# A change to a kernel

A Trainium2 kernel in raw Bass. Each change is traced through the code before it is run; then its result is given, and at the end why.

## The inputs

From the reference program:

~~~python
kernel_name = 'mk_gnn_preln_d4_gnn_r8_56a604'
~~~

The reference program's inputs, by name, type and shape:

~~~text
x: float32 [384, 512]
src: int32 [12672]
dst: int32 [12672]
edge_attr_128: float32 [12672, 128]
edge_type_2: int32 [12672]
L0_gnn_Wq: float32 [512, 512]
L0_gnn_Wk: float32 [512, 512]
L0_gnn_Wv: float32 [512, 512]
L0_gnn_bq: float32 [512]
L0_gnn_bk: float32 [512]
L0_gnn_bv: float32 [512]
L1_gnn_basis1: float32 [30, 512, 512]
L1_gnn_att1: float32 [2, 30]
L1_gnn_gate_w1: float32 [2, 512, 1]
L1_gnn_root1: float32 [512, 512]
L1_gnn_bias1: float32 [512]
L1_gnn_basis2: float32 [30, 512, 512]
L1_gnn_att2: float32 [2, 30]
L1_gnn_gate_w2: float32 [2, 512, 1]
L1_gnn_root2: float32 [512, 512]
L1_gnn_bias2: float32 [512]
L2_gnn_W1: float32 [512, 1024]
L2_gnn_att_src1: float32 [8, 128]
L2_gnn_att_dst1: float32 [8, 128]
L2_gnn_b1: float32 [1024]
L2_gnn_W2: float32 [1024, 512]
L2_gnn_att_src2: float32 [8, 64]
L2_gnn_att_dst2: float32 [8, 64]
L2_gnn_b2: float32 [512]
L3_gnn_W1: float32 [512, 640]
L3_gnn_b1: float32 [512]
L3_gnn_W2: float32 [512, 512]
L3_gnn_b2: float32 [512]
L3_gnn_W_ih: float32 [1536, 512]
L3_gnn_W_hh: float32 [1536, 512]
L3_gnn_b_ih: float32 [1536]
L3_gnn_b_hh: float32 [1536]
L3_gnn_gamma: float32 [512]
L3_gnn_beta: float32 [512]
L3_gnn_run_mean: float32 [512]
L3_gnn_run_var: float32 [512]
~~~

## The kernel

This version passes the check below. Parts that the changes do not touch are left out, as marked.

~~~python
from contextlib import ExitStack
import concourse.bass as bass
import concourse.mybir as mybir
from concourse.alu_op_type import AluOpType as ALU
ACT = mybir.ActivationFunctionType
AX_X = mybir.AxisListType.X
F32 = mybir.dt.float32
F32R = mybir.dt.float32r
BF16 = mybir.dt.bfloat16
F16 = mybir.dt.float16
I32 = mybir.dt.int32
P = 128
N = 384
NT = N // P
F = 512
FC = F // P
E = 12672
ET = E // P
ED = 128
HEADS = 8
D0 = F // HEADS
BASES = 30
REL = 2
LN_EPS = 1e-5
BN_EPS = 1e-5
SLOPE = 0.2
FAR = -1e30
C1, C2 = 128, 64
ROWS = 4
KP = BASES * ROWS
HALF = F // 2
SLOT = 2048
PM = SLOT // F
PB = HALF // ROWS // PM
TB = PB // 4
PS, DS = 3, 4
DB = BASES // 2
EB = 3
SR, VR = 6, 8
NB = 6
BW = N // NB
SLACK = 400
KEY = 1024
LB = 9
WIN = 96
STEP = 32
PAD = 16
LAG = 3
LC = 3
def blocks_of(t):
    per = E // NB
    return [m for m in range(NB) if P * t - SLACK < per * (m + 1) and P * (t + 1) + SLACK > per * m]
VISITS = [(t, m) for t in range(ET) for m in blocks_of(t)]
FIRST = [min(v for v, (t, b) in enumerate(VISITS) if b == m) for m in range(NB)]
LAST = [max(v for v, (t, b) in enumerate(VISITS) if b == m) for m in range(NB)]
PLAIN = [sum(1 for u in range(v + 1) if u not in LAST) for v in range(len(VISITS))]
UPTO = [max(v for v, (u, b) in enumerate(VISITS) if u == t) + 1 for t in range(ET)]
def build(nc, a, out):
    with ExitStack() as ctx:
        def sb(name, shape, dt=F32):
            return ctx.enter_context(nc.sbuf_tensor(name, shape, dt))
        def sem(name):
            return ctx.enter_context(nc.semaphore(name))
        ps = ctx.enter_context(nc.psum_tensor("ps", [P, 8, 512], F32))
# ... lines 65 to 68 left out
        def w_rows(l, r, c):
            return w_mix[l][:, (r * FC + c) * F:(r * FC + c + 1) * F]
# ... lines 71 to 73 left out
        wqkv = node[:, 5888:6656].rearrange("p (c n) -> p c n", c=FC)
# ... lines 75 to 98 left out
        spread = sb("spread", [P, 2, 192])
        gw = sb("gw", [P, 2, FC, REL])
        bqk = sb("bqk", [D0, 2])
# ... lines 102 to 113 left out
        gate = sb("gate", [P, NT, REL])
        ga_w = [mixm[:, 18432:22528].rearrange("p (c n) -> p c n", c=FC),
                mixm[:, 0:4096].rearrange("p (c n) -> p c n", c=2 * FC)]
        ga_wT = [mixm[:, 14336:18432].rearrange("p (j n) -> p j n", j=HEADS),
                 mixm[:, 4096:8192].rearrange("p (j n) -> p j n", j=FC)]
        ga_b = mixm[:, 8192:9728]
        C = [C1, C2]
# ... lines 121 to 163 left out
        with nc.sbuf_tensor("early", [P, 1472], F32) as early:
# ... lines 165 to 172 left out
        with nc.sbuf_tensor("mats", [P, 4, NT, N], F32) as mats:
# ... lines 174 to 179 left out
        nodes_dram = nc.dram_tensor("nodes_scratch", (N, F), F32, kind="Internal").ap()
        ld_x, ld_edge, ld_l0, ld_mixc, ld_l1 = (sem(f"ld_{n}") for n in ("x", "edge", "l0", "mixc", "l1"))
        ld_wvm, ld_row0 = sem("ld_wvm"), sem("ld_row0")
        ld_sp = sem("ld_sp")
        ld_p = [sem(f"ld_p{k}") for k in range(PS)]
        ld_d = [sem(f"ld_d{k}") for k in range(DS)]
        out_sem = sem("out_sem")
# ... lines 187 to 232 left out
        x2_ok = sem("x2_ok")
        ld_ga = [sem("ld_ga0"), sem("ld_ga1")]
        ld_gaT = [sem("ld_gaT0"), sem("ld_gaT1")]
        ld_gaa = sem("ld_gaa")
# ... lines 237 to 298 left out
        def bank3(b, w):
            return bank[b][:, 0:NT * w].rearrange("p (t n) -> p t n", t=NT)
        def cols(t):
            return slice(t * P, (t + 1) * P)
        YB = [5, 0, 4, 5, 0, 4, 5, 0]
        OB = [1, 2, 3]
        def hx_banks(g):
            return ([0, 1, 2], 1) if g else ([0, 1, 2, 3, 6, 7], 2)
# ... lines 307 to 310 left out
        GB = [1, 2, 3, 1, 2, 3, 1, 2, 3]
        block = ctx.enter_context(nc.Block())
        @block.sync
        def _(sp):
            sp.dma_start(edge_i[:], a["edge"]).then_inc(ld_edge, 16)
            sp.dma_start(x[:], a["x"]).then_inc(ld_x, 16)
            sp.dma_start(wqkv, a["wqkv"]).then_inc(ld_l0, 16)
            sp.dma_start(bqk[:], a["bqk"]).then_inc(ld_l0, 16)
            sp.dma_start(spread[0:KP], a["spread"]).then_inc(ld_sp, 16)
            def load_p(b):
                if b >= PS:
                    sp.wait_ge(p_used, b - PS + 1)
                sp.dma_start(ring_p[0:KP, b % PS, :], a["basis_p"][b]).then_inc(ld_p[b % PS], 16)
            load_p(0)
            sp.dma_start(wvm, a["wvm"]).then_inc(ld_wvm, 16)
            for b in range(1, PS):
                load_p(b)
            sp.dma_start(ga_a[0][:], a["ga_a1"]).then_inc(ld_gaa, 16)
            sp.wait_ge(set_ok, 1)
            for e in range(2):
                sp.dma_start(ga_a[1][e * C2:(e + 1) * C2, e], a["ga_a2"][:, e]).then_inc(ld_gaa, 16)
            sp.dma_start(gw[:], a["gw"]).then_inc(ld_l1, 16)
            sp.dma_start(rows[:, 1:3], a["rows"][1:3].partition_broadcast(P)).then_inc(ld_l1, 16)
            for b in range(PS, 8):
                load_p(b)
            sp.dma_start(roots, a["roots"]).then_inc(ld_l1, 16)
            for b in range(8, 24):
                load_p(b)
            sp.dma_start(ga_w[0], a["ga_w1"]).then_inc(ld_ga[0], 16)
            sp.wait_ge(rg_mm, NT)
            sp.dma_start(ga_wT[0], a["ga_w1T"]).then_inc(ld_gaT[0], 16)
            for b in range(24, 2 * PB):
                load_p(b)
            sp.dma_start(w1b[:], a["w1b"]).then_inc(ld_l3, 16)
            sp.dma_start(bn[:], a["bn"]).then_inc(ld_l3, 16)
            sp.wait_ge(p_used, 2 * PB)
            sp.dma_start(ga_b, a["ga_b"].partition_broadcast(P)).then_inc(ld_gab, 16)
            sp.dma_start(b1, a["b1"].partition_broadcast(P)).then_inc(ld_l3, 16)
            sp.wait_ge(mix_done, 4 * BASES)
            sp.dma_start(ga_wT[1], a["ga_w2T"]).then_inc(ld_gaT[1], 16)
            sp.dma_start(ga_w[1], a["ga_w2"]).then_inc(ld_ga[1], 16)
            sp.wait_ge(rg_mm, 2 * NT)
            sp.dma_start(w1a, a["w1a"]).then_inc(ld_l3, 16)
# ... lines 354 to 362 left out
            def edges(i, first):
                for m in range(LB // LC):
                    if not first:
                        sp.wait_ge(sum_ok, i * LB + (LC * m - LB + LC))
                    at = bass.ds(i * (LB // LC) + m, 1)
                    sp.dma_start(ea[:, m:m + 1, :], a["edge_attr"][:, at, :]).then_inc(ld_ea[m], 16)
                    sp.dma_start(idx[:, m:m + 1, :], a["src_idx"][:, at, :]).then_inc(ld_ea[m], 16)
# ... lines 370 to 379 left out
        def _(pool):
            nc.gpsimd.iota(iota32[:], [[1, N]], base=0, channel_multiplier=0,
                           allow_small_or_imprecise_dtypes=True)
            nc.gpsimd.iota(keys, [[KEY, 2], [1, N]], base=0, channel_multiplier=0,
                           allow_small_or_imprecise_dtypes=True)
            for f, end in ((lo_f, 0), (hi_f, 1)):
                t = 0
                while t < ET:
                    edge = min(blocks_of(t)) if end == 0 else max(blocks_of(t)) + 1
                    u = t
                    while u < ET and edge == (min(blocks_of(u)) if end == 0 else max(blocks_of(u)) + 1):
                        u += 1
                    nc.gpsimd.memset(f[:, t:u], float(BW * edge))
                    t = u
            nc.gpsimd.iota(start_f[:], [[STEP, ET // LB], [0, LB]], base=-PAD, channel_multiplier=0,
                           allow_small_or_imprecise_dtypes=True)
            nc.gpsimd.iota(pidx[:], [[0, 1]], base=0, channel_multiplier=1,
                           allow_small_or_imprecise_dtypes=True).then_inc(consts, 1)
            def load_d(k):
                if k >= DS:
                    pool.wait_ge(mix_done, 4 * (k - DS) + 4)
                pool.dma_start(ring_d[:, k % DS, :], a["basis_d"][k]).then_inc(ld_d[k % DS], 16)
            pool.wait_ge(ld_x, 16)
            pool.dma_start(rows[:, 0], a["rows"][0].partition_broadcast(P)).then_inc(ld_row0, 16)
            pool.dma_start(mixc[:], a["mixc"].partition_broadcast(P)).then_inc(ld_mixc, 16)
            pool.wait_ge(ld_l0, 32)
            for k in range(2 * DB):
                load_d(k)
            for n in range(2 * HEADS):
                pool.wait_ge(exg_ok, n + 1)
                hd = n % HEADS
                nc.gpsimd.tensor_tensor(ex[:, hd % 3], ex[:, hd % 3], cnt, ALU.mult).then_inc(pg_ok, 1)
            nc.gpsimd.memset(pool_mark[:], 0.0).then_inc(marks, 1)
            pool.wait_ge(pn_st, 16)
            def mark(n):
                pool.wait_ge(marks, n)
                nc.gpsimd.tensor_tensor(pool_mark[:], pool_mark[:], pool_mark[:], ALU.add).then_inc(marks, 1)
            def gathers(i, first):
                n = 1 if first else i * (LB + LB // LC) + (1 - LB)
                for q in range(LB):
                    if q % LC == 0:
                        pool.wait_ge(ld_ea[q // LC], i * 32 + 32)
                        mark(n)
                        n = n + 1
                    if not first:
                        pool.wait_ge(lo_ok, i * LB + (q - LB + 1))
                        mark(n)
                        n = n + 1
                    nc.gpsimd.indirect_dma_start(
                        out=got[:, q, :], out_offset=None, in_=nodes_dram,
                        in_offset=bass.IndirectOffsetOnAxis(ap=idx[:, q // LC, q % LC:q % LC + 1], axis=0)
                    ).then_inc(ld_got[q], 16)
            gathers(0, True)
            with pool.Fori(1, ET // LB) as i:
                gathers(i, False)
        @block.scalar
        def _(act):
            def ln_act(s, before=None):
                act.wait_ge(ln_var, s + 1)
                nc.scalar.activation(lnv[:], ve[:], ACT.Ln).then_inc(s_step, 1)
                act.wait_ge(s_step, (s if before is None else before) + 1)
                nc.scalar.activation(y0[:], lnv[:], ACT.Exp, scale=-0.5).then_inc(ln_y, 1)
                act.wait_ge(ln_scale, s + 1)
                for t in range(NT):
                    nc.scalar.activation(h[:, t, :], x[:, t, :], ACT.Relu, bias=nbias[:, t:t + 1],
                                         scale=rstd[:, t:t + 1]).then_inc(h_ok, 1)
            def hT_act(s):
                for c in (1, 3):
                    act.wait_ge(hT_mm, FC * s + c + 1)
                    nc.scalar.copy(hT[:, c, :], bank[c][:, 0:N]).then_inc(hT_s, 1)
            def rows_out(n):
                act.wait_ge(p_used, TB * (n + 1))
                l, q = divmod(n, HALF // 64)
                for r in range(REL):
                    to = w_rows(l, r, q // 2)[64 * (q % 2):64 * (q % 2) + 64, :]
                    nc.scalar.copy(to, bank[6 + n % 2][64 * r:64 * r + 64, :]).then_inc(w_cp, 1)
            def relational_act(l):
                act.wait_ge(gate_mm, l + 1)
                nc.scalar.activation(gate[:], bank3(4, REL), ACT.Sigmoid).then_inc(gate_ok, 1)
                for g in range(REL * FC):
                    act.wait_ge(yT_mm, REL * FC * l + g + 1)
                    nc.scalar.copy(yT[:, g, :], bank[YB[g]][:, 0:N]).then_inc(yT_ok, 1)
            ln_act(0)
            hT_act(0)
            act.wait_ge(ld_l0, 32)
            for n, (t_, b) in enumerate(((qT, 0), (kT, 1))):
                act.wait_ge(l0_mm, n + 1)
                nc.scalar.activation(t_, bank[b][0:D0, 0:N], ACT.Identity,
                                     bias=bqk[:, n:n + 1]).then_inc(qk_ok, 1)
            act.wait_ge(l0_mm, 4)
            nc.scalar.activation(mean, bank[3][:, 0:F - D0], ACT.Identity, scale=1.0 / N).then_inc(mean_ok, 1)
            def block_out(m):
                act.wait_ge(blk_mm, m + 1)
                half = slice(BW * (m % 2), BW * (m % 2) + BW)
                for e, cT in enumerate((c1T, c0T)):
                    nc.scalar.copy(cT[half, m // 2, :], bank[4 + m % 2][BW * e:BW * (e + 1), 0:N]).then_inc(blk_cp, 1)
            rows_out(0)
            block_out(0)
            block_out(1)
            rows_out(1)
            block_out(2)
            block_out(3)
            block_out(4)
            rows_out(2)
            block_out(5)
            for t in range(NT):
                act.wait_ge(cnt_mm, t + 1)
                nc.scalar.copy(cnt[:, t, :], bank[t][:, 0:N]).then_inc(cnt_ok, 1)
            for t in range(NT):
                act.wait_ge(sc_ok, t + 1)
                nc.scalar.activation(att[:, t, :], att[:, t, :], ACT.Exp, bias=smax[:, t:t + 1],
                                     scale=float(D0) ** -0.5, accum_out=ssum[:, t:t + 1]).then_inc(ex_ok, 1)
            act.wait_ge(deg_mm, 1)
            nc.scalar.copy(deg_row[:], bank[5][:, 0:N]).then_inc(deg_ok, 1)
            ln_act(1)
            rows_out(3)
            hT_act(1)
            relational_act(0)
            rows_out(4)
            rows_out(5)
            hT_act(2)
            rows_out(6)
            relational_act(1)
            rows_out(7)
            act.wait_ge(set_ok, 1)
            for g in range(2):
# ... lines 506 to 523 left out
                def low(hd):
                    n = g * HEADS + hd
                    act.wait_ge(rb_mm, 2 * n + 2)
                    if n >= 3:
                        act.wait_ge(pv_mm, g * HEADS + max(hd - 2, 0))
                    for t in range(NT):
                        nc.scalar.activation(ex[:, hd % 3, t, :], bank[6 + hd % 2][:, 0:N], ACT.Identity,
                                             bias=as02[:, t, hd:hd + 1]).then_inc(low_ok, 1)
# ... lines 532 to 558 left out
            def window_out(i):
                act.wait_ge(scat, i * LB + LB)
                if not (isinstance(i, int) and i == 0):
                    act.wait_ge(z_used, i)
                nc.scalar.copy(zs, bank[7][0:WIN, :]).then_inc(z_ok, 1)
            def upper(i, first, width):
                for q in range(LB):
                    if width == WIN and q == 2 and not first:
                        window_out(i - 1)
                    act.wait_ge(sum_ok, i * LB + (q + 1))
                    if not (first and q < 3):
                        act.wait_ge(scat, i * LB + (q - 2))
                    nc.scalar.activation(m_hi[:, q % 3, :], got[:, q, :], ACT.Relu).then_inc(hi_ok, 1)
            def all_upper(width):
                upper(0, True, width)
                upper(1, False, width)
                with act.Fori(2, ET // LB) as i:
                    upper(i, False, width)
                if width == WIN:
                    window_out(ET // LB - 1)
# ... lines 579 to 589 left out
        def _(dve):
            steps = [0]
            def link(ins):
                steps[0] += 1
                ins.then_inc(v_step, 1)
                dve.wait_ge(v_step, steps[0])
            def ln_vec(s, fill=()):
                for t in range(NT):
                    ins = nc.vector.bn_stats(stats[:, t, :], x[:, t, :])
                link(ins)
                for t in range(NT):
                    ins = nc.vector.bn_aggr(mv[:, t, :], stats[:, t, :])
                link(ins)
                nc.vector.tensor_scalar(ve[:], mv[:, :, 1], LN_EPS, None, ALU.add).then_inc(ln_var, 1)
                for u in fill:
                    mix(u)
                dve.wait_ge(ln_y, s + 1)
                link(nc.vector.tensor_tensor(y1[:], y0[:], y0[:], ALU.mult))
                link(nc.vector.tensor_tensor(y1[:], y1[:], ve[:], ALU.mult))
                link(nc.vector.tensor_scalar(y1[:], y1[:], -0.5, 1.5, ALU.mult, ALU.add))
                link(nc.vector.tensor_tensor(rstd[:], y0[:], y1[:], ALU.mult))
                nc.vector.scalar_tensor_tensor(out=nbias[:], in0=mv[:, :, 0], scalar=-1.0, in1=rstd[:],
                                               op0=ALU.mult, op1=ALU.mult).then_inc(ln_scale, 1)
            def hT_vec(s):
                for c in (0, 2):
                    dve.wait_ge(hT_mm, FC * s + c + 1)
                    nc.vector.tensor_copy(hT[:, c, :], bank[c][:, 0:N]).then_inc(hT_v, 1)
            flat = mixc[:].rearrange("p l b r -> p (l b) r")
            def mix(u):
                layer, b = divmod(u, BASES)
                k = u // 2
                dve.wait_ge(ld_d[k % DS], 16 * (k // DS + 1))
                basis = ring_d[:, k % DS, (u % 2) * REL * F:(u % 2 + 1) * REL * F]
                for r in range(REL):
                    acc = w_mix[layer][:, (r * FC + 2) * F:(r * FC + 4) * F]
                    scale = flat[:, u:u + 1, r]
                    if b == 0:
                        nc.vector.tensor_scalar(acc, basis, scale, None, ALU.mult).then_inc(mix_done, 1)
                    else:
                        dve.wait_ge(mix_done, 2 * u + r - 1)
                        nc.vector.scalar_tensor_tensor(out=acc, in0=basis, scalar=scale, in1=acc,
                                                       op0=ALU.mult, op1=ALU.add).then_inc(mix_done, 1)
            def gated(l):
                dve.wait_ge(gate_ok, l + 1)
                for r in range(REL):
                    for t in range(NT):
                        nc.vector.tensor_scalar(gx[:, r, t, :], h[:, t, :], gate[:, t, r:r + 1], None,
                                                ALU.mult).then_inc(gx_ok, 1)
# ... lines 638 to 668 left out
            dve.wait_ge(ld_x, 16)
            ln_vec(0)
            dve.wait_ge(out_mm, 1)
            nc.vector.tensor_copy(outside_i[:], bank[5][:, 511:512]).then_inc(out_set, 1)
# ... lines 673 to 676 left out
            def make_s(k, at):
                nc.vector.tensor_scalar(oh_s[:, k, :], keys[:, 0, :], src_f[:, at], None, ALU.is_equal)
            def make_d(k, m, at):
                nc.vector.tensor_scalar(oh_d[:, k], keys[:, :, BW * m:BW * (m + 1)], v_f[:, at], None,
                                        ALU.is_equal).then_inc(oh_ok, 1)
            def visited(v):
                if v in LAST:
                    dve.wait_ge(blk_mm, LAST.index(v) + 1)
                else:
                    dve.wait_ge(oh_used, PLAIN[v])
# ... lines 687 to 694 left out
                        make_d(q, m, slice(q, q + 1))
                    with dve.Fori(1, ET // EB) as i:
                        for q in range(EB):
                            dve.wait_ge(oh_used, i * EB + (m * ET + q - EB + 1))
                            make_s(q, bass.ds(i * EB + q, 1))
                            make_d(q, m, bass.ds(i * EB + q, 1))
            with dve.Else():
                for v, (t, m) in enumerate(VISITS):
                    if m == blocks_of(t)[0]:
                        if t >= SR:
                            visited(UPTO[t - SR] - 1)
                        make_s(t % SR, slice(t, t + 1))
                    if v >= VR:
                        visited(v - VR)
                    make_d(v % VR, m, slice(t, t + 1))
            def both_types(k):
                dve.wait_ge(blk_cp, 4 * (k + 1))
                nc.vector.tensor_tensor(cntT[:, k, :], c0T[:, k, :], c1T[:, k, :], ALU.add).then_inc(cntT_ok, 1)
            both_types(0)
            both_types(1)
            dve.wait_ge(ld_row0, 16)
            dve.wait_ge(l0_mm, 3)
# ... lines 717 to 731 left out
                nc.vector.tensor_tensor(x[:, t, 0:F - D0], x[:, t, 0:F - D0], mean, ALU.add)
            for j in range(NT):
                dve.wait_ge(attT_mm, j + 1)
                nc.vector.tensor_copy(attT[:, j, :], bank[j][:, 0:N]).then_inc(attT_ok, 1)
            dve.wait_ge(ex_ok, NT)
            link(nc.vector.reciprocal(srec[:], ssum[:]))
            dve.wait_ge(ld_mixc, 16)
            mix(0)
            dve.wait_ge(o7_mm, 1)
            for t in range(NT):
                ins = nc.vector.scalar_tensor_tensor(out=x[:, t, F - D0:F], in0=bank3(4, D0)[:, t, :],
                                                     scalar=srec[:, t:t + 1], in1=x[:, t, F - D0:F],
                                                     op0=ALU.mult, op1=ALU.add)
            link(ins)
            ln_vec(1, (1,))
            mix(2)
            hT_vec(1)
            mix(3)
            gated(0)
            dve.wait_ge(ld_l1, 48)
            for t in range(NT):
                nc.vector.tensor_tensor(x[:, t, :], x[:, t, :], rows[:, 2, :], ALU.add)
            for u in range(4, 34):
                mix(u)
            for t in range(NT):
                dve.wait_ge(rg_mm, t + 1)
                link(nc.vector.tensor_tensor(h[:, t, :], bank[OB[t]], rows[:, 1, :], ALU.add))
                nc.vector.tensor_scalar(h[:, t, :], h[:, t, :], 0.0, None, ALU.max).then_inc(h2_ok, 1)
            mix(34)
            hT_vec(2)
            mix(35)
            gated(1)
            for u in range(36, 60):
                mix(u)
            dve.wait_ge(yT_mm, 2 * REL * FC)
            for t in range(NT):
# ... lines 768 to 775 left out
            dve.wait_ge(x2_ok, NT)
            ln_vec(2)
            hT_vec(3)
            def attention_vec(g):
# ... lines 780 to 810 left out
                def leaky(hd):
                    n = done + hd
                    dve.wait_ge(rb_mm, 2 * n + 1)
                    for t in range(NT):
                        dve.wait_ge(low_ok, NT * n + t + 1)
                        ins = nc.vector.scalar_tensor_tensor(
                            out=ex[:, hd % 3, t, :], in0=bank[4 + hd % 2][:, 0:N], scalar=acols[:, t, hd:hd + 1],
                            in1=ex[:, hd % 3, t, :], op0=ALU.add, op1=ALU.max)
                    ins.then_inc(lr_ok, 1)
# ... lines 820 to 855 left out
            link(ins)
            ln_vec(3)
            hT_vec(4)
            dve.wait_ge(bn_y, 1)
# ... lines 860 to 887 left out
            def lower(i, q):
                dve.wait_ge(hi_ok, i * LB + (q + 1))
                nc.vector.scalar_tensor_tensor(out=m_lo[:, q % 3, :], in0=got[:, q % LB, :], scalar=0.0,
                                               in1=m_hi[:, q % 3, :].bitcast(F32), op0=ALU.max,
                                               op1=ALU.subtract).then_inc(lo_ok, 1)
            def messages(i, first, width):
                d = dstw_f if width == WIN else dst_f
                for q in range(LB):
                    dve.wait_ge(ld_got[q], i * 16 + 16)
                    dve.wait_ge(pre_mm, i * LB + (q + 1))
                    nc.vector.tensor_tensor(got[:, q, :], got[:, q, :], bank[4 + q % 3], ALU.add).then_inc(sum_ok, 1)
                    if not (first and q < 3):
                        dve.wait_ge(scat, i * LB + (q - 2))
                    nc.vector.tensor_scalar(oh_r[:, q % 3, 0:width], iota32[:, 0:width],
                                            d[:, bass.ds(i * LB + q, 1)], None, ALU.is_equal)
                    if not (first and q < 1):
                        lower(i, q - 1)
            def all_messages(width):
                messages(0, True, width)
                with dve.Fori(1, ET // LB) as i:
                    messages(i, False, width)
# ... lines 909 to 939 left out
        def _(pe):
            def chain(o, pairs, first=True, last=True):
                for n, (l, r) in enumerate(pairs):
                    ins = nc.tensor.matmul(o, l, r, start=first and n == 0, stop=last and n == len(pairs) - 1)
                return ins
            def transpose_h():
                for c in range(FC):
                    for t in range(NT):
                        ins = nc.tensor.transpose(bank[c][:, cols(t)], h[:, t, cols(c)], ident[:])
                    ins.then_inc(hT_mm, 1)
            def attention_vectors(g):
                pe.wait_ge(ld_gaT[g], 16)
                if g == 0:
                    pe.wait_ge(ld_gaa, 48)
                    v = bank[4][:, 0:FC * 16].rearrange("p (c e n) -> p c e n", c=FC, e=2)
                    for c in range(FC):
                        for hd in range(HEADS):
                            ins = nc.tensor.matmul(v[:, c, :, hd], ga_wT[0][:, hd, cols(c)], ga_a[0][:, hd, :],
                                                   start=True, stop=True)
                else:
                    v = bank[5][:, 0:2 * FC * 16].rearrange("p (c e n) -> p c e n", c=2 * FC, e=2)
                    for c in range(2 * FC):
                        for j in range(FC):
                            ins = nc.tensor.matmul(v[:, c, :, 2 * j:2 * j + 2].rearrange("p s e -> p e s"),
                                                   ga_wT[1][:, j, cols(c)], ga_a[1][:, :, j, :],
                                                   start=True, stop=True)
                ins.then_inc(wa_mm, 1)
            def mix_rows(b):
                n = b // TB
                if b == 0:
                    pe.wait_ge(ld_sp, 16)
                if b % TB == 0 and n >= 2:
                    pe.wait_ge(w_cp, REL * (n - 1))
                pe.wait_ge(ld_p[b % PS], 16 * (b // PS + 1))
                for m in range(PM):
                    j = b % TB * PM + m
                    ins = nc.tensor.matmul(bank[6 + n % 2],
                                           spread[0:KP, b // PB, 60 - ROWS * j:188 - ROWS * j],
                                           ring_p[0:KP, b % PS, m * F:(m + 1) * F], start=j == 0, stop=j == 15)
                ins.then_inc(p_used, 1)
            def relational(l, fill):
                pe.wait_ge(hT_v, 2 * (l + 2))
                pe.wait_ge(hT_s, 2 * (l + 2))
                pe.wait_ge(ld_l1, 48)
                for t in range(NT):
                    ins = chain(bank3(4, REL)[:, t, :], [(hT[:, c, cols(t)], gw[:, l, c, :]) for c in range(FC)])
                ins.then_inc(gate_mm, 1)
                for t in range(NT):
                    chain(bank[OB[t]], [(hT[:, c, cols(t)], roots[:, l, c, :]) for c in range(FC)], last=False)
                pe.wait_ge(gx_ok, REL * NT * (l + 1))
                if l == 0:
                    pe.wait_ge(deg_ok, 1)
                for g in range(REL * FC):
                    r, c = divmod(g, FC)
                    cT = (c0T, c1T)[r]
                    if g >= 3:
                        pe.wait_ge(yT_ok, REL * FC * l + g - 2)
                    chain(bank[YB[g]][:, 0:N], [(gx[:, r, j, cols(c)], cT[:, j, :]) for j in range(NT)]
                          ).then_inc(yT_mm, 1)
                for b in fill:
                    mix_rows(b)
                pe.wait_ge(yT_ok, REL * FC * (l + 1))
                if l == 1:
                    attention_vectors(0)
                def products(c, last=False):
                    for t in range(NT):
                        ins = chain(bank[OB[t]], [(yT[:, r * FC + c, cols(t)], w_rows(l, r, c)) for r in range(REL)],
                                    first=False, last=last)
                        if last:
                            ins.then_inc(rg_mm, 1)
                for c in range(2):
                    pe.wait_ge(w_cp, REL * (4 * l + 2 * c + 2))
                    products(c)
                pe.wait_ge(mix_done, 2 * BASES * (l + 1))
                products(2)
                products(3, True)
            pe.wait_ge(ident_ok, 1)
            pe.wait_ge(out_cnt, 1)
            nc.tensor.matmul(bank[5][:, 511:512], ones[:], outside[:], start=True, stop=True).then_inc(out_mm, 1)
            pe.wait_ge(h_ok, NT)
            transpose_h()
            pe.wait_ge(hT_v, 2)
            pe.wait_ge(hT_s, 2)
            pe.wait_ge(ld_l0, 32)
            for n in range(2):
                chain(bank[n][0:D0, 0:N], [(wqkv[:, c, D0 * n:D0 * (n + 1)], hT[:, c, :]) for c in range(FC)]
                      ).then_inc(l0_mm, 1)
            for t in range(NT):
                ins = chain(bank3(2, D0)[:, t, :], [(hT[:, c, cols(t)], wqkv[:, c, 2 * D0:3 * D0])
                                                    for c in range(FC)])
            ins.then_inc(l0_mm, 1)
            mix_rows(0)
            pe.wait_ge(hsum_ok, 1)
            pe.wait_ge(ld_wvm, 16)
            chain(bank[3][:, 0:F - D0], [(hsum[:, c:c + 1].to_broadcast([P, P]), wvm[:, c, :])
                                         for c in range(FC)]).then_inc(l0_mm, 1)
            def zeros(banks, first):
                for b in banks:
                    ins = nc.tensor.matmul(bank[b], zero[:, 0:1].to_broadcast([P, P]),
                                           zero[:, 0:1].to_broadcast([P, 512]), start=first, stop=not first)
                return ins
            def count(s, k, m, first, last):
                for_s, for_d = oh_s[:, s, :], oh_d[:, k].rearrange("p e n -> p (e n)")
                return nc.tensor.matmul(bank[4 + m % 2][:, 0:N], for_d, for_s, start=first, stop=last)
            pe.wait_ge(out_set, 1)
            strays = pe.value_load(outside_i[0:1, 0:1])
            with pe.If(strays > 0):
                early_rows = {0: range(1, 4), 2: range(4, 8), 5: range(8, 12)}
                for m in range(NB):
                    for b in early_rows.get(m, ()):
                        mix_rows(b)
                    if m >= 2:
                        pe.wait_ge(blk_cp, 2 * (m - 1))
                    zeros([4 + m % 2], True)
                    with pe.Fori(0, ET // EB) as i:
                        for q in range(EB):
                            pe.wait_ge(oh_ok, i * EB + (m * ET + q + 1))
                            count(q, q, m, False, False).then_inc(oh_used, 1)
                    zeros([4 + m % 2], False).then_inc(blk_mm, 1)
            with pe.Else():
                mix_rows(1)
                mix_rows(2)
                for v, (t, m) in enumerate(VISITS):
                    if v == FIRST[m] and m >= 2:
                        pe.wait_ge(blk_cp, 2 * (m - 1))
                    pe.wait_ge(oh_ok, v + 1)
                    ins = count(t % SR, v % VR, m, v == FIRST[m], v == LAST[m])
                    ins.then_inc(blk_mm if v == LAST[m] else oh_used, 1)
                    if v + 1 == UPTO[t] and t % 10 == 9:
                        mix_rows(3 + t // 10)
            pe.wait_ge(qk_ok, 2)
            pe.wait_ge(mean_ok, 1)
            pe.wait_ge(v_ok, 1)
            for k in range(NT):
                pe.wait_ge(cntT_ok, k + 1)
                for t in range(NT):
                    ins = nc.tensor.transpose(bank[t][:, cols(k)], cntT[:, k, cols(t)], ident[:])
                    if k == NT - 1:
                        ins.then_inc(cnt_mm, 1)
                pe.wait_ge(blk_cp, (4, 10, 12)[k])
                nc.tensor.matmul(bank[3 + k][:, 0:N], qT[:, cols(k)], kT, start=True, stop=True).then_inc(sc_mm, 1)
            mix_rows(12)
            pe.wait_ge(cnt_ok, NT)
            pe.wait_ge(ex_ok, NT)
            for j in range(NT):
                for t in range(NT):
                    ins = nc.tensor.transpose(bank[j][:, cols(t)], att[:, t, cols(j)], ident[:])
                ins.then_inc(attT_mm, 1)
            mix_rows(13)
            pe.wait_ge(attT_ok, NT)
            for t in range(NT):
                ins = chain(bank3(4, D0)[:, t, :], [(attT[:, j, cols(t)], v7[:, j, :]) for j in range(NT)])
            ins.then_inc(o7_mm, 1)
            chain(bank[5][:, 0:N], [(ones[:], cnt[:, t, :]) for t in range(NT)]).then_inc(deg_mm, 1)
            for b in (14, 15, 16):
                mix_rows(b)
            pe.wait_ge(h_ok, 2 * NT)
            transpose_h()
            mix_rows(17)
            relational(0, range(18, 24))
            mix_rows(24)
            mix_rows(25)
            pe.wait_ge(h2_ok, NT)
            transpose_h()
            mix_rows(26)
            mix_rows(27)
            relational(1, range(28, 32))
            attention_vectors(1)
            def attention(g):
                nh, kc, inT = C[g], FC * (g + 1), (oT if g else hT)
                done = g * HEADS
                pe.wait_ge(wa_ok, 2)
                chain(bank[4][0:40, 0:N], [(wa[g][:, c, :], inT[:, c, :]) for c in range(kc)]).then_inc(aT_mm, 1)
                pe.wait_ge(aT_ok, 2 * g + 1)
                for t in range(NT):
                    ins = nc.tensor.transpose(bank3(5, 40)[:, t, :], aT[:, cols(t)], ident[0:40, 0:40])
                ins.then_inc(ac_mm, 1)
                pe.wait_ge(ld_ga[g], 16)
                banks, per = hx_banks(g)
                pe.wait_ge(aT_ok, 2 * g + 2)
                pe.wait_ge(aT_lo_ok, g + 1)
                steps = [(n, c) for n in range(len(banks)) for c in range(kc)]
                share = -(-len(steps) // HEADS)
                for hd in range(HEADS):
                    if hd == 1:
                        pe.wait_ge(ac_ok, g + 1)
                    if hd >= 2:
                        pe.wait_ge(far_ok, done + hd - 1)
                    chain(bank[4 + hd % 2][:, 0:N], [(pick[0:HEADS, hd:hd + 1].to_broadcast([HEADS, P]), s_)
                                                     for s_ in (aT_hi[:], aT_lo[:])]).then_inc(as_mm, 1)
                    for n, c in steps[hd * share:(hd + 1) * share]:
                        t, part = divmod(n, per)
                        ins = nc.tensor.matmul(bank[banks[n]], inT[:, c, cols(t)],
                                               ga_w[g][:, c, part * F:(part + 1) * F], start=c == 0, stop=c == kc - 1)
                        if c == kc - 1:
                            ins.then_inc(hx_mm, 1)
                pe.wait_ge(rc_ok, g + 1)
                for t in range(NT):
                    ins = nc.tensor.transpose(bank[4][0:64, cols(t)],
                                              rcols[:, t].rearrange("p e n -> p (e n)").bitcast(F32), ident[:])
                ins.then_inc(rT_mm, 1)
                pe.wait_ge(rT_ok, g + 1)
                pe.wait_ge(hx_ok, 2 * NT + g * NT)
                def row_terms(hd):
                    n = done + hd
                    if hd >= 2:
                        pe.wait_ge(lr_ok, n - 1)
                    for e in range(2):
                        both = slice(32 * e, 32 * e + 2 * HEADS)
                        nc.tensor.matmul(bank[4 + 2 * e + hd % 2][:, 0:N],
                                         pick[both, hd:hd + 1].to_broadcast([2 * HEADS, P]),
                                         rT[both, :], start=True, stop=True).then_inc(rb_mm, 1)
                row_terms(0)
                row_terms(1)
                for hd in range(HEADS):
                    n = done + hd
                    if hd + 2 < HEADS:
                        row_terms(hd + 2)
                    pe.wait_ge(pg_ok, n + 1)
                    if n >= 2:
                        pe.wait_ge(pv_used, n - 1)
                    o = bank3(hd % 2, nh + 1)
                    for j in range(NT):
                        ins = chain(o[:, j, :], [(ex[:, hd % 3, t, cols(j)], hx[g][:, t, hd, :])
                                                 for t in range(NT)])
                    ins.then_inc(pv_mm, 1)
# ... lines 1166 to 1200 left out
            def edge_part(i, q, first):
                if q % LC == 0:
                    pe.wait_ge(ld_ea[q // LC], i * 32 + 32)
                if not (first and q < 3):
                    pe.wait_ge(sum_ok, i * LB + (q - 2))
                nc.tensor.matmul(bank[4 + q % 3], ea[:, q // LC, cols(q % LC)], w1b[:], start=True, stop=True
                                 ).then_inc(pre_mm, 1)
            def scatter_all(i, q):
                pe.wait_ge(lo_ok, i * LB + (q + 1))
                for c in range(FC):
                    for m in (m_hi, m_lo):
                        ins = nc.tensor.matmul(bank[c][:, PAD:PAD + N], m[:, q % 3, cols(c)], oh_r[:, q % 3, :],
                                               start=False, stop=False)
                ins.then_inc(scat, 1)
            def scatter(i, q):
                if q == 0 and not (isinstance(i, int) and i == 0):
                    pe.wait_ge(z_ok, i)
                pe.wait_ge(lo_ok, i * LB + (q + 1))
                for m in (m_hi, m_lo):
                    ins = nc.tensor.matmul(bank[7][0:WIN, :], oh_r[:, q % 3, 0:WIN], m[:, q % 3, :],
                                           start=m is m_hi and q == 0, stop=m is m_lo and q % LB == LB - 1)
                ins.then_inc(scat, 1)
            def sums_all():
                for q in range(LB):
                    edge_part(0, q, True)
                    if q >= LAG:
                        scatter_all(0, q - LAG)
                with pe.Fori(1, ET // LB) as i:
                    for q in range(LB):
                        edge_part(i, q, False)
                        scatter_all(i, q - LAG)
                for q in range(LB - LAG, LB):
                    scatter_all(ET // LB - 1, q)
            def sums_windows():
                def add_window(i):
                    pe.wait_ge(z_ok, i + 1)
                    for c in range(FC):
                        ins = nc.tensor.matmul(bank[c][:, bass.ds(i * STEP, WIN)], zs[:, cols(c)],
                                               ident[0:WIN, 0:WIN], start=False, stop=False)
                    ins.then_inc(z_used, 1)
                def turn(i, first):
                    for q in range(LB):
                        edge_part(i, q, first)
                        if not (first and q < LAG):
                            scatter(i, q - LAG)
                        if q == 4 and not first:
                            add_window(i - 1)
                turn(0, True)
# ... lines 1249 to 1265 left out
            for t in range(NT):
                for e in range(3):
                    if t == 2 and e == 2:
                        pe.wait_ge(gs_v, 1)
                    chain(bank[(3 + 3 * t + e) % 8], [(mT[:, c, cols(t)], w_ih[:, c, e * F:(e + 1) * F])
                                                      for c in range(FC)]).then_inc(gi_mm, 1)
def kernel(**inputs):
# ... lines 1273 to 1275 left out
    def get(name):
        return np.asarray(inputs[name])
    def chunks(w):
        return w.reshape(-1, P, w.shape[1]).transpose(1, 0, 2)
    def by_rows(basis):
        return basis.reshape(BASES, PB, PM, ROWS, F).transpose(1, 3, 0, 2, 4).reshape(PB, KP, SLOT)
    def by_pairs(basis):
        return basis.reshape(DB, 2, 2, P, F).transpose(0, 3, 1, 2, 4).reshape(DB, P, SLOT)
    basis = [get("L1_gnn_basis1"), get("L1_gnn_basis2")]
    spread = np.zeros((ROWS, BASES, 2, 3, 64), np.float32)
    for l in range(2):
        for i in range(ROWS):
            spread[i, :, l, 0:REL, 60 + i] = get(f"L1_gnn_att{l + 1}").T
    spread = spread.reshape(KP, 2, 192)
    lay = {
        "x": chunks(get("x")),
        "edge": np.stack([get(n).reshape(ET, P).T for n in ("src", "dst", "edge_type_2")], axis=1),
        "wqkv": chunks(np.concatenate([get(f"L0_gnn_W{n}")[:, F - D0:] for n in "qkv"], axis=1)),
        "bqk": np.stack([get("L0_gnn_bq")[F - D0:], get("L0_gnn_bk")[F - D0:]], axis=1),
        "wvm": chunks(get("L0_gnn_Wv")[:, :F - D0]),
        "rows": np.stack([get("L0_gnn_bv"), get("L1_gnn_bias1"), get("L1_gnn_bias2")]),
        "mixc": np.stack([get("L1_gnn_att1").T, get("L1_gnn_att2").T]),
        "gw": np.stack([get(f"L1_gnn_gate_w{l}")[:, :, 0].reshape(REL, FC, P).transpose(2, 1, 0) for l in (1, 2)], axis=1),
        "roots": np.stack([chunks(get("L1_gnn_root1")), chunks(get("L1_gnn_root2"))], axis=1),
        "spread": spread,
        "basis_p": np.concatenate([by_rows(b[:, :HALF]) for b in basis]),
        "basis_d": np.concatenate([by_pairs(b[:, HALF:]) for b in basis]),
        "ga_w1": chunks(get("L2_gnn_W1")),
        "ga_w1T": chunks(get("L2_gnn_W1").T),
        "ga_w2": chunks(get("L2_gnn_W2")),
# ... lines 1306 to 1323 left out
    for name, v in lay.items():
        v = np.ascontiguousarray(v)
        arrays[f"{name}_dram"] = v
        aps[name] = nc.dram_tensor(f"{name}_dram", v.shape, mybir.dt.from_np(v.dtype), kind="ExternalInput").ap()
    out = nc.dram_tensor("out_dram", (N, F), F32, kind="ExternalOutput").ap()
# ... lines 1329 to 1332 left out
~~~

## The check

Each version is built for the chip and then run in the instruction-level simulator with its race detector on. The run must end, and the outputs must be finite and agree with the reference within bounds. A version can fail by a data race, a semaphore race, a deadlock, NaN or inf, wrong values, a read of memory that it has not written, or a refusal by the build. The simulator fills memory that was never written with NaN and refuses most reads of bytes that still belong to an earlier tile. The race detector takes semaphore waits and drains, with what follows from them, as order. Queue order serves between TensorE's matmuls and transposes, except in the row-tile case below; on another engine it does not order a compute instruction's write after an earlier compute instruction's read, whatever the distance. It also counts as data races, when nothing orders them, two engines on one PSUM bank and 32-partition quadrant, reads included; two matmuls from different row tiles of one tiling mode into one bank and quadrant; and two Pool instructions in which different Q7 cores both read or both write the same 16 partitions, the cores being counted from each operand's start partition. A wait on an engine's compute instruction covers its earlier compute instructions. Most reads of SBUF or PSUM bytes last written under another tensor's name are refused, padding included.

## Change 1, to the kernel above

~~~diff
--- before.py
+++ after.py
@@ -314,17 +314,17 @@
         def _(sp):
             sp.dma_start(edge_i[:], a["edge"]).then_inc(ld_edge, 16)
             sp.dma_start(x[:], a["x"]).then_inc(ld_x, 16)
-            sp.dma_start(wqkv, a["wqkv"]).then_inc(ld_l0, 16)
-            sp.dma_start(bqk[:], a["bqk"]).then_inc(ld_l0, 16)
-            sp.dma_start(spread[0:KP], a["spread"]).then_inc(ld_sp, 16)
             def load_p(b):
                 if b >= PS:
                     sp.wait_ge(p_used, b - PS + 1)
                 sp.dma_start(ring_p[0:KP, b % PS, :], a["basis_p"][b]).then_inc(ld_p[b % PS], 16)
+            sp.dma_start(spread[0:KP], a["spread"]).then_inc(ld_sp, 16)
             load_p(0)
+            sp.dma_start(wqkv, a["wqkv"]).then_inc(ld_l0, 16)
+            sp.dma_start(bqk[:], a["bqk"]).then_inc(ld_l0, 16)
+            load_p(1)
             sp.dma_start(wvm, a["wvm"]).then_inc(ld_wvm, 16)
-            for b in range(1, PS):
-                load_p(b)
+            load_p(2)
             sp.dma_start(ga_a[0][:], a["ga_a1"]).then_inc(ld_gaa, 16)
             sp.wait_ge(set_ok, 1)
             for e in range(2):
@@ -334,9 +334,9 @@
             for b in range(PS, 8):
                 load_p(b)
             sp.dma_start(roots, a["roots"]).then_inc(ld_l1, 16)
+            sp.dma_start(ga_w[0], a["ga_w1"]).then_inc(ld_ga[0], 16)
             for b in range(8, 24):
                 load_p(b)
-            sp.dma_start(ga_w[0], a["ga_w1"]).then_inc(ld_ga[0], 16)
             sp.wait_ge(rg_mm, NT)
             sp.dma_start(ga_wT[0], a["ga_w1T"]).then_inc(ld_gaT[0], 16)
             for b in range(24, 2 * PB):
@@ -402,7 +402,7 @@
             pool.wait_ge(ld_x, 16)
             pool.dma_start(rows[:, 0], a["rows"][0].partition_broadcast(P)).then_inc(ld_row0, 16)
             pool.dma_start(mixc[:], a["mixc"].partition_broadcast(P)).then_inc(ld_mixc, 16)
-            pool.wait_ge(ld_l0, 32)
+            pool.wait_ge(ld_wvm, 16)
             for k in range(2 * DB):
                 load_d(k)
             for n in range(2 * HEADS):
@@ -479,8 +479,8 @@
             rows_out(1)
             block_out(2)
             block_out(3)
+            rows_out(2)
             block_out(4)
-            rows_out(2)
             block_out(5)
             for t in range(NT):
                 act.wait_ge(cnt_mm, t + 1)
@@ -489,13 +489,13 @@
                 act.wait_ge(sc_ok, t + 1)
                 nc.scalar.activation(att[:, t, :], att[:, t, :], ACT.Exp, bias=smax[:, t:t + 1],
                                      scale=float(D0) ** -0.5, accum_out=ssum[:, t:t + 1]).then_inc(ex_ok, 1)
+            rows_out(3)
             act.wait_ge(deg_mm, 1)
             nc.scalar.copy(deg_row[:], bank[5][:, 0:N]).then_inc(deg_ok, 1)
             ln_act(1)
-            rows_out(3)
             hT_act(1)
+            rows_out(4)
             relational_act(0)
-            rows_out(4)
             rows_out(5)
             hT_act(2)
             rows_out(6)
@@ -698,6 +698,9 @@
                             dve.wait_ge(oh_used, i * EB + (m * ET + q - EB + 1))
                             make_s(q, bass.ds(i * EB + q, 1))
                             make_d(q, m, bass.ds(i * EB + q, 1))
+                dve.wait_ge(ld_mixc, 16)
+                for u in range(8):
+                    mix(u)
             with dve.Else():
                 for v, (t, m) in enumerate(VISITS):
                     if m == blocks_of(t)[0]:
@@ -707,6 +710,10 @@
                     if v >= VR:
                         visited(v - VR)
                     make_d(v % VR, m, slice(t, t + 1))
+                    if v + 1 == UPTO[t] and t % 12 == 11:
+                        if t == 11:
+                            dve.wait_ge(ld_mixc, 16)
+                        mix(t // 12)
             def both_types(k):
                 dve.wait_ge(blk_cp, 4 * (k + 1))
                 nc.vector.tensor_tensor(cntT[:, k, :], c0T[:, k, :], c1T[:, k, :], ALU.add).then_inc(cntT_ok, 1)
@@ -735,23 +742,22 @@
                 nc.vector.tensor_copy(attT[:, j, :], bank[j][:, 0:N]).then_inc(attT_ok, 1)
             dve.wait_ge(ex_ok, NT)
             link(nc.vector.reciprocal(srec[:], ssum[:]))
-            dve.wait_ge(ld_mixc, 16)
-            mix(0)
+            mix(8)
             dve.wait_ge(o7_mm, 1)
             for t in range(NT):
                 ins = nc.vector.scalar_tensor_tensor(out=x[:, t, F - D0:F], in0=bank3(4, D0)[:, t, :],
                                                      scalar=srec[:, t:t + 1], in1=x[:, t, F - D0:F],
                                                      op0=ALU.mult, op1=ALU.add)
             link(ins)
-            ln_vec(1, (1,))
-            mix(2)
+            ln_vec(1, (9,))
+            mix(10)
             hT_vec(1)
-            mix(3)
+            mix(11)
             gated(0)
             dve.wait_ge(ld_l1, 48)
             for t in range(NT):
                 nc.vector.tensor_tensor(x[:, t, :], x[:, t, :], rows[:, 2, :], ALU.add)
-            for u in range(4, 34):
+            for u in range(12, 34):
                 mix(u)
             for t in range(NT):
                 dve.wait_ge(rg_mm, t + 1)
@@ -1016,6 +1022,7 @@
             pe.wait_ge(ident_ok, 1)
             pe.wait_ge(out_cnt, 1)
             nc.tensor.matmul(bank[5][:, 511:512], ones[:], outside[:], start=True, stop=True).then_inc(out_mm, 1)
+            mix_rows(0)
             pe.wait_ge(h_ok, NT)
             transpose_h()
             pe.wait_ge(hT_v, 2)
@@ -1028,7 +1035,7 @@
                 ins = chain(bank3(2, D0)[:, t, :], [(hT[:, c, cols(t)], wqkv[:, c, 2 * D0:3 * D0])
                                                     for c in range(FC)])
             ins.then_inc(l0_mm, 1)
-            mix_rows(0)
+            mix_rows(1)
             pe.wait_ge(hsum_ok, 1)
             pe.wait_ge(ld_wvm, 16)
             chain(bank[3][:, 0:F - D0], [(hsum[:, c:c + 1].to_broadcast([P, P]), wvm[:, c, :])
@@ -1044,7 +1051,7 @@
             pe.wait_ge(out_set, 1)
             strays = pe.value_load(outside_i[0:1, 0:1])
             with pe.If(strays > 0):
-                early_rows = {0: range(1, 4), 2: range(4, 8), 5: range(8, 12)}
+                early_rows = {0: range(2, 4), 2: range(4, 8), 4: range(8, 12), 5: range(12, 14)}
                 for m in range(NB):
                     for b in early_rows.get(m, ()):
                         mix_rows(b)
@@ -1057,16 +1064,14 @@
                             count(q, q, m, False, False).then_inc(oh_used, 1)
                     zeros([4 + m % 2], False).then_inc(blk_mm, 1)
             with pe.Else():
-                mix_rows(1)
-                mix_rows(2)
                 for v, (t, m) in enumerate(VISITS):
                     if v == FIRST[m] and m >= 2:
                         pe.wait_ge(blk_cp, 2 * (m - 1))
                     pe.wait_ge(oh_ok, v + 1)
                     ins = count(t % SR, v % VR, m, v == FIRST[m], v == LAST[m])
                     ins.then_inc(blk_mm if v == LAST[m] else oh_used, 1)
-                    if v + 1 == UPTO[t] and t % 10 == 9:
-                        mix_rows(3 + t // 10)
+                    if v + 1 == UPTO[t] and t % 8 == 7:
+                        mix_rows(2 + t // 8)
             pe.wait_ge(qk_ok, 2)
             pe.wait_ge(mean_ok, 1)
             pe.wait_ge(v_ok, 1)
@@ -1078,32 +1083,31 @@
                         ins.then_inc(cnt_mm, 1)
                 pe.wait_ge(blk_cp, (4, 10, 12)[k])
                 nc.tensor.matmul(bank[3 + k][:, 0:N], qT[:, cols(k)], kT, start=True, stop=True).then_inc(sc_mm, 1)
-            mix_rows(12)
+            mix_rows(14)
             pe.wait_ge(cnt_ok, NT)
             pe.wait_ge(ex_ok, NT)
             for j in range(NT):
                 for t in range(NT):
                     ins = nc.tensor.transpose(bank[j][:, cols(t)], att[:, t, cols(j)], ident[:])
                 ins.then_inc(attT_mm, 1)
-            mix_rows(13)
+            mix_rows(15)
             pe.wait_ge(attT_ok, NT)
             for t in range(NT):
                 ins = chain(bank3(4, D0)[:, t, :], [(attT[:, j, cols(t)], v7[:, j, :]) for j in range(NT)])
             ins.then_inc(o7_mm, 1)
             chain(bank[5][:, 0:N], [(ones[:], cnt[:, t, :]) for t in range(NT)]).then_inc(deg_mm, 1)
-            for b in (14, 15, 16):
+            for b in (16, 17, 18):
                 mix_rows(b)
             pe.wait_ge(h_ok, 2 * NT)
             transpose_h()
-            mix_rows(17)
-            relational(0, range(18, 24))
-            mix_rows(24)
-            mix_rows(25)
+            mix_rows(19)
+            relational(0, range(20, 26))
+            mix_rows(26)
             pe.wait_ge(h2_ok, NT)
             transpose_h()
-            mix_rows(26)
             mix_rows(27)
-            relational(1, range(28, 32))
+            mix_rows(28)
+            relational(1, range(29, 32))
             attention_vectors(1)
             def attention(g):
                 nh, kc, inT = C[g], FC * (g + 1), (oT if g else hT)
~~~

### Trace

1. The hunks, in order.
 - sync: `wqkv`/`bqk` (`ld_l0`), `spread` (`ld_sp`), `load_p(0..2)` (`ring_p`, `ld_p`) and `wvm` are reordered.
 - sync: the `ga_w[0]` load (`mixm[:, 18432:22528]`, `ld_ga[0]`) moves from after `load_p(23)` to before `load_p(8)`.
 - Pool: `pool.wait_ge(ld_l0, 32)` becomes `ld_wvm, 16` before the `ring_d` loads.
 - Activation: `rows_out(2)`, `(3)`, `(4)` move earlier (banks 6/7, `w_cp`, `w_mix`).
 - Vector: `mix(0..7)` move into both branches of the count (`ring_d`, `ld_d`, `ld_mixc`, `mix_done`); later mixes are renumbered.
 - TensorE: `mix_rows` calls are renumbered and moved, including the fills, now `relational(0, range(20, 26))` and `relational(1, range(29, 32))` (banks 6/7, `p_used`, `ld_p`).

2. Opening of the sync queue. `load_p` is now defined before its first call. `load_p(0..2)` have b < PS = 3, so no wait. `spread`, `wqkv`, `bqk` and `wvm` all go out with no wait between them. `mix_rows(0)` moved up before `transpose_h()`; it waits `ld_sp` 16 and `ld_p[0]` 16, both coming from unconditional DMAs, and writes bank 6. No printed TensorE or Activation line uses bank 6 at that stage. `mix_rows(1)` waits `ld_p[1]` 16. Closed by the lack of any wait ahead of those DMAs.

3. Pool. `ld_wvm` reaches 16 from one DMA with no wait in front. The old wait also showed that `wqkv` had landed, but the wait guards the time of `ring_d` writes. Do `wqkv` readers or other early data share `ring_d`'s bytes? The allocation of `ring_d` is left out, so this stays open. `load_d(0..3)` have no further wait; `load_d(4)` waits `mix_done` 4.

4. Vector mixes. `mix(0)` at t = 11, `mix(1)` at t = 23, up to `mix(7)` at t = 95, since 95 < ET = 99. That is eight mixes, u = 0..7, and the later calls are 8, 9, 10, 11, 12..33, then 34, 35 and 36..59: every u once. `mix(1)` waits `mix_done >= 2*1+r-1`, thus 1 and 2; `mix(0)` gives 2. `mix(7)` reads k = 3, first load, `ld_d[3]` 16. In the strays branch the same eight run after the loops. `ld_mixc` is waited once in each branch. The DMAs come from the Pool queue, which at that point has waited only for `ld_wvm`. Counts are sound.

5. TensorE in the Else count. `mix_rows(2 + t//8)` at t = 7, 15, ..., 95 gives b = 2..13, twelve calls; then 14, 15, then 16, 17, 18, then 19, then 20..25 inside `relational(0)`, 26, 27, 28, and 29..31. Every b once. Strays branch: 2..3, 4..7, 8..11, 12..13, the same set.

6. Does Activation's new order block the count? `rows_out(2)` waits `p_used` TB*3 = 12, met by `mix_rows(11)` at t = 79. Before it TensorE needs `blk_cp` at `FIRST[m]`: m = 5 needs 8, from `block_out(0..3)`, which precede `rows_out(2)`. `mix_rows(8)` (n = 2) needs `w_cp` 2 from `rows_out(0)`; `mix_rows(12)` (n = 3) needs 4 from `rows_out(1)`. Both precede. In the strays branch b = 8..11 run at m = 4, before block 4 finishes. No cycle.

7. `rows_out(3)` waits `p_used` 16, met by `mix_rows(15)`. In front of that TensorE waits `cnt_ok` and `ex_ok`, both incremented earlier on Activation. `rows_out(4)` waits 20, met by `mix_rows(19)`, which comes just after `transpose_h()`; that waits `h_ok` from `ln_act(1)`, ahead on Activation. `mix_rows(20)` (n = 5) needs `w_cp` 8 from `rows_out(3)`; `mix_rows(24)` (n = 6) needs 10 from `rows_out(4)`, now before `relational_act(0)`. The drain side is consistent.

8. The supply side of the ring. The sync queue runs:
`for b in range(8, 24): load_p(b)`, then `sp.wait_ge(rg_mm, NT)`, then the `ga_wT[0]` load, then `for b in range(24, 2 * PB): load_p(b)`.
PB = 256/4/4 = 16, so the last loop covers 24..31. Is tile 24 needed before `rg_mm` reaches 3?
 - Inside `relational(0, range(20, 26))`, `for b in fill: mix_rows(b)` calls `mix_rows(24)`.
 - It waits `ld_p[b % PS], 16 * (b // PS + 1)`: `ld_p[0] >= 16*9 = 144`.
 - Loads into slot 0 before the sync wait: b = 0, 3, 6, 9, 12, 15, 18, 21, eight loads, value 128. The ninth is b = 24, behind the wait.
 - `rg_mm` is incremented by `ins.then_inc(rg_mm, 1)` in `products(3, True)`, on the TensorE queue after the fill loop in that same `relational(0)` call.
So TensorE waits for a load that the sync engine will not issue until TensorE has gone on.

9. Test of the finding. In the old kernel the fill was `range(18, 24)`, ending at 23, and `mix_rows(24)` came after `relational(0)`; there the wait fitted. On the sync queue around this wait, the diff moved only `ga_w[0]` and left `sp.wait_ge(rg_mm, NT)` ahead of b = 24. No printed line increments `rg_mm` or `ld_p` elsewhere, and the cycle holds in both count branches, since b = 24 sits in `relational(0)` either way. `mix_rows(22)` and `(23)` have their loads: `load_p(23)` waits `p_used` 21, met by `mix_rows(20)`.

10. The early `ga_w[0]` load. It now follows `load_p(7)`, which waited `p_used` 5, so it can start around t = 23 of the count; before, it followed `p_used` 21. Does `mixm[:, 18432:22528]` hold early data (one-hots, count tables) still in use? The views on those columns are left out, so a race is possible but not shown.

11. The second fill, `range(29, 32)`, and `mix_rows(28)` come after `rg_mm` 3, so their loads would be free. `rows_out(6)` waits 28 and `rows_out(7)` 32: met by `mix_rows(27)` and `(31)`. The fault is limited to b = 24 and 25.

12. Weighing. The cycle between `mix_rows(24)` on `ld_p[0]` 144 and the sync queue on `rg_mm` 3 is certain on every schedule. The possible overlap of the early loads with left-out views is only a suspicion, though it would be met earlier if real. The forecast is a deadlock in layer 0 of the relational part.

Verdict before the run: it deadlocks (chance of passing: 2 in 100).

### Result

The version deadlocked.

~~~text
DeadlockException: Deadlock detected!
simulate(): machine quiescent with 55 timeline(s) still parked — deadlock:
  core 0 I-112: parked on SemWait { wait: SyncWait { sync_type: semaphore, id: 156, ant_name: Some("rg_mm"), wait_mode: sem_ge_imm, wait_value: Some(3), wait_reg: None }, receive_overhead_ns: 0 }
  core 0 I-2257: parked on SemWait { wait: SyncWait { sync_type: semaphore, id: 156, ant_name: Some("rg_mm"), wait_mode: sem_ge_imm, wait_value: Some(1), wait_reg: None }, receive_overhead_ns: 7 }
  core 0 I-276: parked on SemWait { wait: SyncWait { sync_type: semaphore, id: 158, ant_name: Some("mix_done"), wait_mode: sem_ge_imm, wait_value: Some(72), wait_reg: None }, receive_overhead_ns: 8 }
  core 0 I-4137: parked on SemWait { wait: SyncWait { sync_type: semaphore, id: 108, ant_name: Some("ld_p0"), wait_mode: sem_ge_imm, wait_value: Some(144), wait_reg: None }, receive_overhead_ns: 29 }
[cut]
~~~

## Trying a fix

Steps 8 and 9 found this cycle. In the cut message, `I-4137` fits `mix_rows(24)` awaiting `ld_p0` 144, and `I-112` fits sync awaiting `rg_mm` 3. Tile 25 has the same fault on `ld_p[1]`. Sync must issue both loads before `sp.wait_ge(rg_mm, NT)`, which keeps the longer fill.

~~~diff
--- before.py
+++ after.py
@@ -336,9 +336,9 @@
             sp.dma_start(roots, a["roots"]).then_inc(ld_l1, 16)
             sp.dma_start(ga_w[0], a["ga_w1"]).then_inc(ld_ga[0], 16)
-            for b in range(8, 24):
+            for b in range(8, 26):
                 load_p(b)
             sp.wait_ge(rg_mm, NT)
             sp.dma_start(ga_wT[0], a["ga_w1T"]).then_inc(ld_gaT[0], 16)
-            for b in range(24, 2 * PB):
+            for b in range(26, 2 * PB):
                 load_p(b)
             sp.dma_start(w1b[:], a["w1b"]).then_inc(ld_l3, 16)
~~~

`load_p(24)` and `load_p(25)` wait for `p_used` 22 and 23, met by `mix_rows(21)` and `mix_rows(22)` in the same fill, so both loads precede their readers. The loops still cover each tile once, and tile 26 is read only after `rg_mm` 3. The slots keep their `p_used` guards. The main risk is an aliasing race on left-out views, from the early mixes or the early `ga_w[0]` load, though the first run got past those points. Chance of passing: 83 in 100.

The patched version passed the check.

The run confirms that issuing loads 24 and 25 ahead of `rg_mm` 3 ends the deadlock; the patched version was not run on a chip. The patch cures the fault: `ga_wT[0]` is issued behind two more loads, and each hunk of the change stays. "longer fill" is false: both fills hold six tiles. Sync "must" is too strong: ending the fill at 23 and calling `mix_rows(24)` and `mix_rows(25)` after `relational(0)` would also serve by the printed code; that version was not run.

## Why change 1 failed

The deciding rule comes from the code: two queues deadlock when each waits on an increment that stands behind the other's wait. In the kernel before the change the fill ended at 23, and `mix_rows(24)` came after `relational(0)`, so TensorE raised `rg_mm` before it asked for that tile.

A chip would hang too (not run), since the Trainium skill's page "Debugging Trainium Hangs" names unsatisfiable semaphore waits as a cause.

The trace in hindsight. The forecast was right, and by the real cause. Step 8 decided it.

Step 4 is false in one clause: "which at that point has waited only for `ld_wvm`". The `mixc` DMA is issued after `pool.wait_ge(ld_x, 16)` and before the `ld_wvm` wait; the `ring_d` loads follow both waits. Its mix counts hold.

Steps 3 and 10 rested on left-out allocations. The patched version keeps the earlier `ga_w[0]` load and the `ld_wvm` wait, so its pass closes both doubts for the path simulated. The failing run alone does not. Whether the strays branch was simulated is not shown.

To carry over. When ring consumers are moved earlier or renumbered across a phase, find for each consumer the producer's matching load, and check that no wait ahead of that load needs an increment that can come only after the consumer has run, whether on the consumer's own queue or through another.
